# A change to a kernel

A Trainium2 kernel in raw Bass. Each change is traced through the code before it is run; then its result is given, and at the end why.

## The inputs

The reference program's inputs, by name, type and shape:

~~~text
L0_attn_x: float32 [4, 1024, 128]
L0_attn_log_A_diag: float32 [128, 16]
L0_attn_B_w: float32 [16, 128]
L0_attn_C_w: float32 [128, 16]
L0_attn_D_vec: float32 [128]
L0_ffn_ln1_w: float32 [128]
L0_ffn_ln1_b: float32 [128]
L0_ffn_ln2_w: float32 [128]
L0_ffn_ln2_b: float32 [128]
L0_ffn_conv_w: float32 [128, 1, 3]
L0_ffn_attn_w: float32 [128, 384]
L0_ffn_proj_w: float32 [128, 128]
L0_ffn_router_w: float32 [128, 4]
L0_ffn_expert_wv: float32 [4, 128, 1024]
L0_ffn_expert_proj: float32 [4, 512, 128]
~~~

## The kernel

This version passes the check below. Parts that the changes do not touch are left out, as marked.

~~~python
from contextlib import ExitStack
import numpy as np
import concourse.bass as bass
from concourse import mybir
F32 = mybir.dt.float32
BF16 = mybir.dt.bfloat16
U32 = mybir.dt.uint32
ALU = mybir.AluOpType
ACT = mybir.ActivationFunctionType
AX_X = mybir.AxisListType.X
P = 128
NB = 4
T = 1024
D = 128
S = 16
CH = 8
# ... lines 17 to 19 left out
HG = 4
KT = T // P
NE = 4
DFF = 512
FT = DFF // P
EPS = 1e-5
TILES = NB * KT + NE
REGION = NB * T + P
ROWS = NE * REGION + NE * P
DI = D + 1
# ... lines 30 to 37 left out
C_DS = C_SIN + T
C_DD = C_DS + S
C_PU = C_DD + 8
C_PI = C_PU + 1
C_CM = C_PI + CH
C_ONE = C_CM + CH
C_LOW = C_ONE + P
C_K = C_LOW + P
C_TI = C_K + NB * KT
C_ER = C_TI + TILES
C_P = C_ER + NE
C_ID = C_P + 1
# ... lines 50 to 79 left out
class Chain:
    def __init__(self, eng, sem):
        self.eng, self.sem, self.base, self.n = eng, sem, 0, 0
# ... lines 83 to 87 left out
    def link(self, ins):
        self.done(ins)
        self.sync()
# ... lines 91 to 109 left out
def place(n, heads, i):
    at = heads.index(i)
    per = 4 if n == 128 else 2 if n == 256 else 1
    return at // per, (at % per) * n
def layer_kernel(nc, const, x, log_a, b_w, c_w, d_vec, ln1_w, ln1_b, ln2_w, ln2_b, conv_w,
                 attn_w, proj_w, router_w, expert_wv, expert_proj, out):
    ctx = ExitStack()
    with ctx:
        def sb(name, shape, dt=F32):
            return ctx.enter_context(nc.sbuf_tensor(name, shape, dt))
        def sem(name):
            return ctx.enter_context(nc.semaphore(name))
        cst = sb("cst", [P, C_COS])
        small = sb("small", [P, C_ALL - C_DS])
        def con(at, n):
            return small[:, at - C_DS:at - C_DS + n]
# ... lines 126 to 131 left out
        w_proj = sb("w_proj", [P, D])
        w_router = sb("w_router", [P, NE])
        vecs = sb("vecs", [P, 8])
        x1 = sb("x1", [P, NB, CH, D])
        v_all = sb("v_all", [P, NB, KT, NH, VC])
        o_all = sb("o_all", [P, NB, KT, D])
        eps_t = sb("eps_t", [P, 1])
        ones = sb("ones", [32, P])
        zero3 = sb("zero3", [3, T], BF16)
        region = nc.sbuf_base + 64 - nc.sbuf_base % 64
# ... lines 142 to 184 left out
        cG = ra("cG", [P, G])
        pu = ra("pu", [P, P])
        pi = ra("pi", [P, CH, D])
# ... lines 188 to 195 stand in the diff
        mx = [rb(f"mx{n}", [P, 4, KT]) for n in range(2)]
        mxb = [rb(f"mxb{n}", [P, 4, 4]) for n in range(2)]
        m_neg = rb("m_neg", [32, P])
        m_res = rb("m_res", [32, P])
        m_part = [rb(f"m_part{j}", [32, P], BF16) for j in range(3)]
# ... lines 201 to 226 stand in the diff
        tiles_e = rc("tiles_e", [P, NE])
        cum_e = rc("cum_e", [P, NE])
        jump_e = rc("jump_e", [P, NE])
# ... lines 230 to 232 left out
        tile_expert = rc("tile_expert", [P, TILES], U32)
# ... lines 234 to 243 left out
        ps = ctx.enter_context(nc.psum_tensor("ps", [P, 8, 512], F32))
        def banks(a, n):
            return ps[:, a:a + n, :].rearrange("p a c -> p (a c)")
        q_parts = nc.dram_tensor("q_parts", (NB, NH, 3, HD, T), BF16, kind="Internal").ap()
        k_parts = nc.dram_tensor("k_parts", (NB, NH, 3, HD, T), BF16, kind="Internal").ap()
        h_sorted = nc.dram_tensor("h_sorted", (ROWS, DI), F32, kind="Internal").ap()
# ... lines 250 to 254 left out
        s_experts = sem("experts_loaded")
# ... lines 256 to 288 left out
        s_stage = [sem(f"slot_staged{g}") for g in range(HG)]
# ... lines 290 to 292 left out
        s_mr = sem("max_reduced")
# ... lines 294 to 298 left out
        s_es = sem("exp_scores_ready")
        s_ex = sem("exp_done")
        s_pv = sem("unit_weighted")
# ... lines 302 to 325 stand in the diff
        s_ysc = sem("expert_out_released")
        s_id = sem("token_numbers_kept")
        s_aT = sem("activations_transposed")
# ... lines 329 to 341 left out
        s_res = [sem(f"result_ready{u}") for u in range(2)]
        s_out = [sem(f"result_stored{u}") for u in range(2)]
        block = ctx.enter_context(nc.Block())
# ... lines 345 to 355 stand in the diff
            return 4 * (k - slot) + 16
        @block.sync
        def _(sp):
            for dst, src in (
# ... lines 360 to 364 left out
            ):
                sp.dma_start(dst, src).then_inc(s_params, 16)
# ... lines 367 to 377 left out
            ):
                sp.dma_start(dst, src).then_inc(s_weights, 16)
# ... lines 380 to 393 left out
            def stage(b, g):
                q_g = q_parts[b].rearrange("h j d t -> (j d) h t")[:, 4 * g:4 * g + 4, :]
                k_g = k_parts[b].rearrange("h j d t -> (j d) h t")[:, 4 * g:4 * g + 4, :]
                for i in range(3):
                    sp.dma_start(qs[g][24 * i:24 * i + 24, :, :], q_g).then_inc(s_stage[g], 16)
                    for j in range(3):
                        at = 24 * i + 8 * j
                        sp.dma_start(ks[g][at:at + 8, :, :], k_g[8 * i:8 * i + 8]).then_inc(s_stage[g], 16)
                sp.dma_start(qs[g][96:99, :, :], zero3[:, :].unsqueeze(1).broadcast_to([3, 4, T])
                             ).then_inc(s_stage[g], 16)
            def max_rows(n, g):
                sp.wait_ge(s_mp, n + 1)
                for j in range(3):
                    sp.dma_start(qs[g][96 + j:97 + j, :, :], m_part[j][:, :]).then_inc(s_mrow, 16)
            for g in range(HG):
                stage(0, g)
                if g == 1:
                    for e in range(NE):
                        sp.dma_start(w_exp[:, e, 0:2 * DFF], expert_wv[e]).then_inc(s_experts, 16)
                        sp.dma_start(w_exp[:, e, 2 * DFF:WE].rearrange("p (f d) -> p f d", d=D),
                                     expert_proj[e].rearrange("(f p) d -> p f d", p=P)
                                     ).then_inc(s_experts, 16)
            for g in range(HG):
                if g >= 1:
                    max_rows(g - 1, g - 1)
                if g >= 2:
                    sp.wait_ge(s_es, NEU * (g - 1))
                    stage(1, g - 2)
            with sp.Fori(1, NB - 1) as b:
                for g in range(HG):
                    max_rows(4 * b + g - 1, (g + 3) % 4)
                    sp.wait_ge(s_es, NEU * (4 * b + g - 1))
                    stage(b + 1 if g >= 2 else b, (g + 2) % 4)
            for g in range(HG):
                n = 4 * (NB - 1) + g
                max_rows(n - 1, (g + 3) % 4)
                if g < 2:
                    sp.wait_ge(s_es, NEU * (n - 1))
# ... lines 432 to 438 left out
            for u in range(2):
                sp.wait_ge(s_scat[u], 16 * 2 * CH)
            sp.wait_ge(s_tail, 16 * NE)
            def load_tile(k, slot, wait=True):
# ... lines 443 to 446 left out
                sp.dma_start(h_row[slot][:, :], h_sorted[bass.ds(row, P), :]).then_inc(s_hrow[slot], 16)
# ... lines 448 to 461 left out
            with sp.Fori(0, 2) as i:
                for u in range(2):
                    sp.wait_ge(s_res[u], i + 1 + RES_CREDIT)
                    sp.dma_start(out_v[2 * i + u], zz[u][:, :, 0:D]).then_inc(s_out[u], 16)
            for u in range(2):
                sp.wait_ge(s_out[u], 32 + OUT_CREDIT)
        @block.tensor
        def _(pe):
            mm = nc.tensor.matmul
            def tp(out_, in_, k=P):
                return nc.tensor.transpose(out_, in_, ident[0:k, 0:k])
            pe.sem_inc(s_mr, MR_CREDIT)
            pe.sem_inc(s_ex, EX_CREDIT)
            for u in range(2):
# ... lines 476 to 483 stand in the diff
            tp(ps[:, 1, 0:P], a_rep[:, :, :].rearrange("d j s -> d (j s)"))
            tp(ps[:, 1, P:2 * P], c_rep[:, :, :].rearrange("d j s -> d (j s)"))
            tp(ps[:, 2, 0:G], lg_g[:, :], G)
            tp(ps[:, 2, G:2 * G], cw_g[:, :], G).then_inc(s_set_pe, 1)
# ... lines 488 to 553 left out
            def max_unit(n, b, g, idx):
# ... lines 555 to 558 left out
                pe.wait_ge(s_mr, NMU * n + idx - 1 + MR_CREDIT)
# ... lines 560 to 570 left out
            def exp_unit(n, g, idx):
# ... lines 572 to 575 left out
                pe.wait_ge(s_ex, NEU * n + idx - 1 + EX_CREDIT)
# ... lines 577 to 588 left out
                last.then_inc(s_es, 1)
            def weigh(n, par, idx):
# ... lines 591 to 595 left out
                pe.wait_ge(s_ex, NEU * n + idx + 1 + EX_CREDIT)
                for a, h in enumerate(heads):
                    last = mm(ps[VW * h:VW * h + VW, OBANK, q0 - 512 * half:512],
                              vs[par][:, j, h, :], pT[idx % 4][:, a * nq:(a + 1) * nq],
                              start=(j == 0), stop=(j == 4 * half + 3), skip_group_check=True)
                last.then_inc(s_pv, 1)
            def turn_max(n, par):
                pe.wait_ge(s_mg, n + 1)
                tp(ps[0:32, MISC, 0:P], mx[par][:, :, :].rearrange("p h t -> p (h t)")).then_inc(s_mt, 1)
            def turn_out(n, half):
                pe.wait_ge(s_oc, 2 * n + half + 1 + OC_CREDIT)
# ... lines 607 to 613 stand in the diff
                    while mn is not None and done_m < min(upto, NMU):
                        max_unit(mn, mb, mg, done_m)
                        done_m += 1
                weighed = 0
                for k in range(NEU):
                    if en is None:
# ... lines 620 to 625 stand in the diff
                    if k == 5:
                        if not first_exp:
                            pe.wait_ge(s_on, 2 * en)
                        if not last_exp:
                            turn_max(en + 1, (eg + 1) % 2)
                    if k == 14:
                        if not last_exp:
                            pe.wait_ge(s_mn, en + 2)
                        turn_out(en, 0)
                    while k - weighed >= 2:
                        weigh(en, eg % 2, weighed)
                        weighed += 1
                if en is None:
                    maxima(4)
                    if mn > 0:
                        turn_max(mn - 1, (mg + 1) % 2)
                    maxima(NMU)
                else:
                    while weighed < NEU:
                        weigh(en, eg % 2, weighed)
                        weighed += 1
            step(0, 0, 0, None, None)
            step(1, 0, 1, None, None)
            step(2, 0, 2, 0, 0, first_exp=True)
            step(3, 0, 3, 1, 1)
# ... lines 651 to 694 stand in the diff
            def turn_tile(k, s4):
                pe.wait_ge(s_hrow[s4], tile_turn(k, s4))
                if not isinstance(k, int) or k > 0:
                    pe.wait_ge(s_hTt, k)
                tp(ps[:, HBANK, 0:P], h_row[s4][:, 0:D]).then_inc(s_tT, 1)
# ... lines 700 to 714 left out
            def down(k, s2, first=False):
# ... lines 716 to 719 left out
                for f in range(FT):
                    at = 2 * DFF + f * D
# ... lines 722 to 746 left out
        def _(act):
            A = nc.scalar.activation
            for k in range(2):
                act.sem_inc(s_stored[k], STORED_CREDIT)
            act.sem_inc(s_pv, PV_CREDIT)
            act.sem_inc(s_ot, OT_CREDIT)
            act.wait_ge(s_params, 16 * 8)
            A(lg_d[:, :], lg_d[:, :], ACT.Exp)
            A(lg_g[:, :], lg_g[:, :], ACT.Exp).then_inc(s_set_act, 1)
            act.wait_ge(s_set_dve, 2)
            A(pu[:, :], aT[:, :], ACT.Exp, scale=small[:, C_PU - C_DS:C_PU - C_DS + 1])
            for r in range(CH):
                at = C_PI - C_DS + r
# ... lines 760 to 764 left out
            with act.Fori(0, 2) as i:
                for u in range(2):
                    act.wait_ge(s_xtr[u], i + 1)
                    A(xT[u][:, 0:4, :], ps[:, 4 * u, :].rearrange("p (r c) -> p r c", c=P),
                      ACT.Copy).then_inc(s_xTa[u], 1)
                for m in range(2):
                    for u in range(2):
                        act.wait_ge(s_var[u], 2 * i + m + 1)
                        src = mv[u][:, :, 1] if m == 0 else sc[u][:, 3, :]
                        A(sc[u][:, 4 * m, :], src, ACT.Sqrt, bias=eps_t[:, 0:1]).then_inc(s_sd[u], 1)
# ... lines 775 to 782 left out
                for k in range(2):
                    for u in range(2):
# ... lines 785 to 787 left out
                        A(part[k][0][:, :], tq[k][:, :], ACT.Copy).then_inc(s_cast1[k], 1)
                        act.wait_ge(s_rest1[k], m + 1)
                        A(part[k][1][:, :], tr[k][:, :], ACT.Copy).then_inc(s_cast2[k], 1)
# ... lines 791 to 796 left out
            def negate_max(n, first=False):
# ... lines 798 to 800 left out
                A(m_neg[:, :], ps[0:32, 5, 0:P], ACT.Copy, scale=-1.0).then_inc(s_mn, 1)
            def copy_out(n, half):
                units = HALF0 if half == 0 else NEU
# ... lines 804 to 810 stand in the diff
                    pair = 2 * (k % 2)
                    w = nq * len(heads)
                    if nq == 384:
                        src = ps[:, pair:pair + 2, 0:nq]
                        dst = pT[k % 4][:, 0:w].rearrange("p (h q) -> p h q", h=2)
                    else:
# ... lines 817 to 822 stand in the diff
                        negate_max(max_n)
                copy_out(n, 1)
            negate_max(0, first=True)
            exps(0, 1)
            exps(1, 2)
# ... lines 828 to 847 stand in the diff
                    act.wait_ge(s_gv, 2 * (k - 1))
                A(hT_t[s2][:, :], ps[:, 6, 0:P], ACT.Identity, scale=vecs[:, 2:3], bias=vecs[:, 3:4]
                  ).then_inc(s_hTt, 1)
            def silu(k, s2, first=False):
# ... lines 852 to 854 left out
                A(gate[s2][:, :], ps[:, 2 * s2, :], ACT.Silu).then_inc(s_sg, 1)
# ... lines 856 to 873 left out
                work(TILES - 4 + j, j)
            silu(TILES - 1, 1)
            activations_turned(TILES - 2, 0)
# ... lines 877 to 884 stand in the diff
            chain = Chain(dve, s_dve)
            for k in range(2):
                dve.sem_inc(s_cast3[k], CAST3_CREDIT)
            def merge_halves(to, stats, tmp):
                m0, m1, v0, v1 = (stats[:, :, c] for c in (1, 4, 2, 5))
                V.tensor_tensor(tmp[:, 0, :], m0, m1, ALU.add)
                V.tensor_tensor(tmp[:, 1, :], m0, m1, ALU.subtract)
                chain.link(V.tensor_tensor(tmp[:, 2, :], v0, v1, ALU.add))
                V.tensor_scalar(to[:, :, 0], tmp[:, 0, :], 0.5, None, ALU.mult)
                chain.link(V.scalar_tensor_tensor(out=tmp[:, 3, :], in0=tmp[:, 1, :], scalar=0.25,
                                                  in1=tmp[:, 1, :], op0=ALU.mult, op1=ALU.mult))
                return V.scalar_tensor_tensor(out=to[:, :, 1], in0=tmp[:, 2, :], scalar=1.0 / D,
                                              in1=tmp[:, 3, :], op0=ALU.mult, op1=ALU.add)
# ... lines 898 to 912 left out
            V.tensor_tensor(diag_d[:, :], diag_d[:, :], ident, ALU.add).then_inc(s_set_dve, 1)
# ... lines 914 to 929 left out
            for r in range(CH):
                at = C_CM - C_DS + r
# ... lines 932 to 937 left out
            base = chain.n
            with dve.Fori(0, 2) as i:
# ... lines 940 to 971 left out
                for u in range(2):
                    dve.wait_ge(s_hT[u], i + 1)
                    for k in range(3):
                        if k == 0:
                            ins = V.tensor_scalar(hc[u][:, :], hT[u][:, 0:T], vecs[:, 4:5], None, ALU.mult)
                        else:
                            ins = V.scalar_tensor_tensor(out=hc[u][:, :], in0=hT[u][:, k:T + k],
# ... lines 979 to 1003 left out
            def reduce_unit(n, par, idx):
                t, k0, nk, heads, chunk = MAXU[idx]
                dve.wait_ge(s_ms, NMU * n + idx + 1)
# ... lines 1007 to 1009 left out
                V.tensor_reduce(dst, ps[:, 6 + idx % 2, 0:m * nk].rearrange("p (h k) -> p h k", h=m),
                                AX_X, ALU.max).then_inc(s_mr, 1)
            def combine(n, par):
                dve.wait_ge(s_mr, NMU * (n + 1) + MR_CREDIT)
                V.tensor_tensor(mx[par][:, :, 4:8], mx[par][:, :, 4:8], mxb[par][:, :, :], ALU.max
                                ).then_inc(s_mg, 1)
            def normalise(n, b, eg, half):
                dve.wait_ge(s_ot, 2 * n + half + 1 + OT_CREDIT)
                o = ps[:, 5, :].rearrange("p (t h d) -> p t h d", t=4, h=4)
                chain.link(V.reciprocal(rden[half][:, :, :], o[:, :, :, HD]))
                dst = o_all[:, b, 4 * half:4 * half + 4, 32 * eg:32 * eg + 32].rearrange(
                    "p t (h d) -> p t h d", d=HD)
                V.tensor_tensor(dst, o[:, :, :, 0:HD], rden[half][:, :, :].unsqueeze(3).broadcast_to([P, 4, 4, HD]),
                                ALU.mult).then_inc(s_on, 1)
            def step(mn, mg, en, eb, eg, pb, first_exp=False):
                if mn is not None:
                    for idx in range(NMU):
                        if idx == 0 and en is not None:
                            dve.wait_ge(s_mt, mn - 1)
                        reduce_unit(mn, mg % 2, idx)
                        if idx == 8 and en is not None and not first_exp:
                            normalise(en - 1, pb, (eg - 1) % 4, 1)
                        if idx == 32 and en is not None:
                            normalise(en, eb, eg, 0)
                    combine(mn, mg % 2)
                else:
                    normalise(en - 1, pb, (eg - 1) % 4, 1)
                    normalise(en, eb, eg, 0)
# ... lines 1038 to 1042 left out
            base = chain.base + chain.n
            with dve.Fori(1, NB) as b:
                chain.base, chain.n = base + B_CHAIN * (b - 1), 0
                for g in range(HG):
                    step(4 * b + g, g, 4 * b + g - 2, b - 1 if g < 2 else b, (g + 2) % 4,
# ... lines 1048 to 1126 stand in the diff
            V.tensor_scalar(jump_e[:, :], tiles_e[:, :], -float(P), float(REGION), ALU.mult, ALU.add)
            chain.link(V.tensor_tensor(past[:, :, :], con(C_TI, TILES).unsqueeze(2).broadcast_to([P, TILES, NE]),
                                       cum_e[:, :].unsqueeze(1).broadcast_to([P, TILES, NE]), ALU.is_ge))
            chain.link(V.tensor_tensor(past_j[:, :, :], past[:, :, :],
                                       jump_e[:, :].unsqueeze(1).broadcast_to([P, TILES, NE]), ALU.mult))
            V.tensor_reduce(tile_f[:, 0, :], past[:, :, :], AX_X, ALU.add)
            chain.link(V.tensor_reduce(tile_f[:, 1, :], past_j[:, :, :], AX_X, ALU.add))
            V.tensor_scalar(tile_expert[:, :], tile_f[:, 0, :], float(NE - 1), None, ALU.min)
            V.scalar_tensor_tensor(out=tile_row[:, :], in0=con(C_TI, TILES), scalar=float(P), in1=tile_f[:, 1, :],
                                   op0=ALU.mult, op1=ALU.add).then_inc(s_plan, 1)
# ... lines 1137 to 1143 left out
            def keep_numbers(k, s4, first=False):
# ... lines 1145 to 1147 left out
                V.tensor_copy(y_id[s4][:, :], h_row[s4][:, D:DI].bitcast(U32)).then_inc(s_id, 1)
# ... lines 1149 to 1158 left out
            with dve.Fori(2, TILES // 4) as m:
                for j in range(4):
                    weigh_values(4 * m + j, j % 2)
                    keep_numbers(4 * m + j, j)
# ... lines 1163 to 1170 stand in the diff
                chain.base, chain.n = base + F_CHAIN * i, 0
                for u in range(2):
                    dve.wait_ge(s_yg[u], 16 * (i + 1))
                    dve.wait_ge(s_res[u], i + RES_CREDIT)
                    V.tensor_tensor(x2[u][:, :, :], yg[:, 2 * i + u, :, :], x1[:, 2 * i + u, :, :], ALU.add
# ... lines 1176 to 1193 stand in the diff
            pool.wait_ge(s_weights, 16 * 10)
            for k in range(2):
                w = w_qkv[:, k * D:(k + 1) * D].rearrange("c (h a d) -> c h a d", a=2, d=HD // 2)
                r = w_rot[:, k * D:(k + 1) * D].rearrange("c (h a d) -> c h a d", a=2, d=HD // 2)
                G_.tensor_copy(r[:, :, 0, :], w[:, :, 1, :])
                G_.tensor_copy(r[:, :, 1, :], w[:, :, 0, :])
# ... lines 1200 to 1203 left out
            G_.memset(decay[:, :, 0:1], 0.0).then_inc(s_set_pool, 1)
            with pool.Fori(0, 2) as i:
# ... lines 1206 to 1210 left out
                for k in range(2):
                    for u in range(2):
                        m = 2 * i + u
                        pool.wait_ge(s_rope[u], 2 * i + k + 1 + ROPE_CREDIT)
                        G_.tensor_tensor(tq[k][:, :], tq[k][:, :], tr[k][:, :], ALU.add).then_inc(s_sum[k], 1)
# ... lines 1216 to 1230 left out
            G_.memset(vs[1][:, :, :, :].rearrange("p t h c -> p (t h c)"), 0.0).then_inc(s_clear, 1)
# ... lines 1232 to 1236 left out
            def max_parts(n, first=False):
# ... lines 1238 to 1240 left out
                G_.tensor_tensor(m_part[0][:, :], m_neg[:, :], ones[:, :], ALU.mult).then_inc(s_mpc, 1)
                pool.wait_ge(s_mpc, 3 * n + 1)
                G_.tensor_tensor(m_res[:, :], m_neg[:, :], m_part[0][:, :], ALU.subtract).then_inc(s_mpc, 1)
                pool.wait_ge(s_mpc, 3 * n + 2)
                G_.tensor_tensor(m_part[1][:, :], m_res[:, :], ones[:, :], ALU.mult).then_inc(s_mpc, 1)
                pool.wait_ge(s_mpc, 3 * n + 3)
                G_.tensor_tensor(m_part[2][:, :], m_res[:, :], m_part[1][:, :], ALU.subtract).then_inc(s_mp, 1)
            values(0, 0, 0)
            values(1, 0, 1)
            for g in range(HG):
                if g >= 2:
                    pool.wait_ge(s_pv, NEU * (g - 1) + PV_CREDIT)
                    values(g, 0, g)
                max_parts(g, first=(g == 0))
            with pool.Fori(1, NB) as b:
                for g in range(HG):
                    n = 4 * b + g
# ... lines 1258 to 1287 stand in the diff
                pool.sem_inc(s_ysc, 1)
                G_.indirect_dma_start(out=y_rows, out_offset=bass.IndirectOffsetOnAxis(ap=y_id[s4][:, 0:1], axis=0),
                                      in_=y_row[s4][:, :], in_offset=None).then_inc(s_yst[s4], 16)
            with pool.Fori(0, TILES // 4) as m:
# ... lines 1292 to 1297 left out
def kernel(**inputs):
# ... lines 1299 to 1304 left out
    for name, a in [("constants", constants())] + [(n, inputs[n]) for n in _INS]:
        a = _np.ascontiguousarray(a)
        arrays[f"in_{name}_dram"] = a
        args.append(nc.dram_tensor(f"in_{name}_dram", a.shape, _mybir.dt.from_np(a.dtype), kind="ExternalInput").ap())
    for i, (shape, dtype) in enumerate(_OUTS):
        dt = _mybir.dt.from_np(_np.dtype(dtype))
        args.append(nc.dram_tensor(f"out_{i}_dram", shape, dt, kind="ExternalOutput").ap())
# ... lines 1312 to 1314 left out
~~~

## The check

Each version is built for the chip and then run in the instruction-level simulator with its race detector on. The run must end, and the outputs must be finite and agree with the reference within bounds. A version can fail by a data race, a semaphore race, a deadlock, NaN or inf, wrong values, a read of memory that it has not written, or a refusal by the build. The simulator fills memory that was never written with NaN and refuses most reads of bytes that still belong to an earlier tile.

## Change 1, to the kernel above

~~~diff
--- before.py
+++ after.py
@@ -188,8 +188,10 @@
         ph = ra("ph", [P, CH, G])
         phc = ra("phc", [P, CH, G])
         rb = Region()
-        qs = [rb(f"qs{g}", [P, 4, T], BF16) for g in range(HG)]
-        ks = [rb(f"ks{g}", [P, 4, T], BF16) for g in range(HG)]
+        qs, ks = [], []
+        for g in range(HG):
+            qs.append(rb(f"qs{g}", [P, 4, T], BF16))
+            ks.append(rb(f"ks{g}", [P, 4, T], BF16))
         vs = [rb(f"vs{g}", [P, KT, 4, VW]) for g in range(2)]
         pT = [rb(f"pT{n}", [P, T]) for n in range(4)]
         oT = [rb(f"oT{n}", [P, 512]) for n in range(2)]
@@ -201,26 +203,25 @@
         rden = [rb(f"rden{n}", [P, 4, 4]) for n in range(2)]
         w_exp = rb("w_exp", [P, NE, WE])
         rc = Region()
-        o_in = [rc(f"o_in{u}", [P, KT, D]) for u in range(2)]
-        ocT = [rc(f"ocT{u}", [P, P, CH]) for u in range(2)]
+        turned_c = [rc(f"turned_c{u}", [P, T]) for u in range(2)]
         x2 = [rc(f"x2{u}", [P, CH, D]) for u in range(2)]
         zz = [rc(f"zz{u}", [P, CH, DI]) for u in range(2)]
-        h2T = [rc(f"h2T{u}", [P, CH, P]) for u in range(2)]
         stc = [rc(f"stc{u}", [P, CH, 6]) for u in range(2)]
         mvc = [rc(f"mvc{u}", [P, CH, 2]) for u in range(2)]
         hvc = [rc(f"hvc{u}", [P, 4, CH]) for u in range(2)]
-        scc = [rc(f"scc{u}", [P, 4, CH]) for u in range(2)]
-        lmax = [rc(f"lmax{u}", [P, CH]) for u in range(2)]
-        pick = [rc(f"pick{u}", [P, CH, NE]) for u in range(2)]
-        left = [rc(f"left{u}", [P, CH]) for u in range(2)]
-        rowc = [rc(f"rowc{u}", [P, NE]) for u in range(2)]
-        incl = [rc(f"incl{u}", [P, CH, NE]) for u in range(2)]
-        offs = [rc(f"offs{u}", [P, NE]) for u in range(2)]
-        rank = [rc(f"rank{u}", [P, CH]) for u in range(2)]
+        scc = [rc(f"scc{u}", [P, 2, CH]) for u in range(2)]
+        lmax = rc("lmax", [P, CH])
+        pick = rc("pick", [P, CH, NE])
+        left = rc("left", [P, CH])
+        rowc = rc("rowc", [P, NE])
+        incl = rc("incl", [P, CH, NE])
+        offs = rc("offs", [P, NE])
+        last_row = rc("last_row", [P, NE])
+        rank = rc("rank", [P, CH])
         count = rc("count", [P, NE])
         zero8 = rc("zero8", [P, CH])
         dest = rc("dest", [P, NB, CH], U32)
-        dest_now = [rc(f"dest_now{u}", [P, CH], U32) for u in range(2)]
+        assert rc.at <= region + 4 * 4 * T * 2
         tail = rc("tail", [P, NE], U32)
         zrow = rc("zrow", [P, 2 * NE, DI])
         above = rc("above", [P, NE, NB * KT])
@@ -302,24 +303,23 @@
         s_oc = sem("half_copied")
         s_ot = sem("half_transposed")
         s_on = sem("half_normalised")
-        s_oin = [sem(f"o_staged{u}") for u in range(2)]
-        s_otr = [sem(f"o_transposed{u}") for u in range(2)]
-        s_oca = [sem(f"ocT_copied{u}") for u in range(2)]
-        s_pj = [sem(f"projected{u}") for u in range(2)]
-        s_x2 = [sem(f"x2_ready{u}") for u in range(2)]
-        s_acc = [sem(f"acc_started{u}") for u in range(2)]
-        s_varc = [sem(f"variance2_ready{u}") for u in range(2)]
-        s_sdc = [sem(f"deviation2_ready{u}") for u in range(2)]
-        s_zz = [sem(f"zz_ready{u}") for u in range(2)]
-        s_zt = [sem(f"zz_transposed{u}") for u in range(2)]
-        s_h2 = [sem(f"h2T_ready{u}") for u in range(2)]
-        s_lg = [sem(f"logits_ready{u}") for u in range(2)]
-        s_pk = [sem(f"experts_picked{u}") for u in range(2)]
-        s_rc = [sem(f"rows_counted{u}") for u in range(2)]
-        s_rp = [sem(f"ranks_ready{u}") for u in range(2)]
-        s_dest = [sem(f"rows_chosen{u}") for u in range(2)]
+        s_otr = sem("o_transposed")
+        s_oca = sem("o_turned")
+        s_pj = sem("projected")
+        s_x2 = sem("x2_ready")
+        s_acc = sem("x1_x2_summed")
+        s_varc = sem("variance2_ready")
+        s_sdc = sem("deviation2_ready")
+        s_zz = sem("zz_ready")
+        s_zt = sem("zz_transposed")
+        s_h2 = sem("h2_turned")
+        s_lg = sem("logits_ready")
+        s_rc = sem("rows_counted")
+        s_rp = sem("ranks_ready")
+        s_dest = sem("rows_chosen")
+        s_varf = [sem(f"variance3_ready{u}") for u in range(2)]
+        s_sdf = [sem(f"deviation3_ready{u}") for u in range(2)]
         s_scat = [sem(f"tokens_scattered{u}") for u in range(2)]
-        s_zfree = [sem(f"zz_free{u}") for u in range(2)]
         s_plan = sem("tiles_planned")
         s_tail = sem("tails_cleared")
         s_zrow = sem("zeros_ready")
@@ -345,11 +345,17 @@
         VC_CREDIT = ROPE_CREDIT = CAST3_CREDIT = 1
         STORED_CREDIT = 16
         MR_CREDIT, EX_CREDIT, PV_CREDIT, OC_CREDIT, OT_CREDIT = 2, 2, 4, 1, 2
-        OTR_CREDIT, OUT_CREDIT, ZFREE_CREDIT, PK_CREDIT, RES_CREDIT = 1, 16, 1, 1, 1
+        OUT_CREDIT, RES_CREDIT = 16, 1
         NMU, NEU = len(MAXU), len(EXPU)
         STAGE = 16 * 13
         MROW = 16 * 3
         HALF0 = sum(1 for e in EXPU if e[0] == 0)
+        AT_O = (0, 6, 20, 43)
+        AT_P = (3, 17, 31, 44)
+        AT_Z = (10, 24, 38, 45)
+        AT_L = (13, 27, 41, 46)
+        AT_R = (15, 29, 42, 47)
+        AT_END = 52
         def tile_turn(k, slot):
             if isinstance(k, int):
                 return 16 * (k // 4 + 1)
@@ -476,8 +482,6 @@
                 pe.sem_inc(s_vc[u], VC_CREDIT)
                 pe.sem_inc(s_rope[u], ROPE_CREDIT)
             pe.sem_inc(s_oc, OC_CREDIT)
-            for u in range(2):
-                pe.sem_inc(s_rp[u], PK_CREDIT)
             pe.wait_ge(s_params, 16 * 8)
             tp(ps[:, 0, 0:S], bw_s[:, :], S).then_inc(s_set_pe, 1)
             pe.wait_ge(s_set_dve, 1)
@@ -607,7 +611,57 @@
                 for t in range(4):
                     last = tp(ps[:, MISC, t * P:(t + 1) * P], oT[half][:, t * P:(t + 1) * P])
                 last.then_inc(s_ot, 1)
-            def step(mn, mb, mg, en, eg, first_exp=False, last_exp=False):
+            def beside(at):
+                for b in range(NB):
+                    if at == AT_O[b]:
+                        turn_o(b)
+                    if at == AT_P[b]:
+                        project(b)
+                    if at == AT_Z[b]:
+                        turn_normal(b)
+                    if at == AT_L[b]:
+                        logits(b)
+                    if at == AT_R[b]:
+                        count_before(b)
+            def turn_o(b):
+                pe.wait_ge(s_on, 2 * 4 * (b + 1))
+                if b == 0:
+                    pe.wait_ge(s_mr, NMU * 4 * NB + MR_CREDIT)
+                elif b < NB - 1:
+                    pe.wait_ge(s_x2, b)
+                else:
+                    pe.wait_ge(s_dest, b)
+                for t in range(KT):
+                    last = tp(ps[:, 6 + t // 4, (t % 4) * P:(t % 4 + 1) * P], o_all[:, b, t, :])
+                last.then_inc(s_otr, 1)
+            def project(b):
+                pe.wait_ge(s_oca, b + 1)
+                if b > 0:
+                    pe.wait_ge(s_dest, b)
+                oc = turned_c[b % 2][:, :].rearrange("c (p r) -> c p r", r=CH)
+                for r in range(CH):
+                    last = mm(ps[:, 6 + r // 4, (r % 4) * P:(r % 4 + 1) * P], oc[:, :, r], w_proj[:, :],
+                              start=(r % 4 == 0), stop=True, skip_group_check=True)
+                last.then_inc(s_pj, 1)
+            def turn_normal(b):
+                pe.wait_ge(s_zz, b + 1)
+                if b < 2:
+                    pe.wait_ge(s_oca, b + 2)
+                for r in range(CH):
+                    last = tp(ps[:, 6 + r // 4, (r % 4) * P:(r % 4 + 1) * P], zz[b % 2][:, r, 0:D])
+                last.then_inc(s_zt, 1)
+            def logits(b):
+                pe.wait_ge(s_h2, b + 1)
+                for r in range(CH):
+                    last = mm(ps[:, 6, r * NE:(r + 1) * NE], turned_c[b % 2][:, r * P:(r + 1) * P],
+                              w_router[:, :], start=(r == 0), stop=True, skip_group_check=True)
+                last.then_inc(s_lg, 1)
+            def count_before(b):
+                pe.wait_ge(s_rc, b + 1)
+                mm(ps[:, 7, 0:NE], con(C_LOW, P), rowc[:, :], start=True, stop=True, skip_group_check=True)
+                mm(ps[:, 7, NE:2 * NE], con(C_ONE, P), rowc[:, :], start=False, stop=True,
+                   skip_group_check=True).then_inc(s_rp, 1)
+            def step(mn, mb, mg, en, eg, first_exp=False, last_exp=False, at=None):
                 done_m = 0
                 def maxima(upto):
                     nonlocal done_m
@@ -620,6 +674,8 @@
                         break
                     exp_unit(en, eg, k)
                     maxima((k + 1) * NMU // NEU)
+                    if at is not None:
+                        beside(at + k)
                     if k == 2 and not first_exp:
                         pe.wait_ge(s_on, 2 * en - 1)
                         turn_out(en - 1, 1)
@@ -651,44 +707,15 @@
             with pe.Fori(1, NB) as b:
                 for g in range(HG):
                     step(4 * b + g, b, g, 4 * b + g - 2, (g + 2) % 4)
-            step(None, None, None, 4 * NB - 2, 2)
-            step(None, None, None, 4 * NB - 1, 3, last_exp=True)
+            step(None, None, None, 4 * NB - 2, 2, at=0)
+            step(None, None, None, 4 * NB - 1, 3, last_exp=True, at=NEU)
             pe.wait_ge(s_on, 2 * 4 * NB - 1)
             turn_out(4 * NB - 1, 1)
+            for at in range(2 * NEU, AT_END):
+                beside(at)
+            pe.wait_ge(s_experts, 16 * 2 * NE)
             pe.wait_ge(s_on, 2 * 4 * NB)
-            pe.wait_ge(s_experts, 16 * 2 * NE)
-            with pe.Fori(0, 2) as i:
-                for u in range(2):
-                    pe.wait_ge(s_oin[u], i + 1)
-                    for t in range(KT):
-                        last = tp(ps[:, 4 * u + t // 4, (t % 4) * P:(t % 4 + 1) * P], o_in[u][:, t, :])
-                    last.then_inc(s_otr[u], 1)
-                for u in range(2):
-                    pe.wait_ge(s_oca[u], i + 1)
-                    for r in range(CH):
-                        last = mm(ps[:, 4 * u + 2 + r // 4, (r % 4) * P:(r % 4 + 1) * P],
-                                  ocT[u][:, :, r], w_proj[:, :], start=(r % 4 == 0), stop=True,
-                                  skip_group_check=True)
-                    last.then_inc(s_pj[u], 1)
-                for u in range(2):
-                    pe.wait_ge(s_zz[u], i + 1)
-                    for r in range(CH):
-                        last = tp(ps[:, 4 * u + r // 4, (r % 4) * P:(r % 4 + 1) * P], zz[u][:, r, 0:D])
-                    last.then_inc(s_zt[u], 1)
-                for u in range(2):
-                    pe.wait_ge(s_h2[u], i + 1)
-                    for r in range(CH):
-                        last = mm(ps[:, 4 * u + 2, r * NE:(r + 1) * NE], h2T[u][:, r, :], w_router[:, :],
-                                  start=(r == 0), stop=True, skip_group_check=True)
-                    last.then_inc(s_lg[u], 1)
-                for u in range(2):
-                    pe.wait_ge(s_rc[u], i + 1)
-                    mm(ps[:, 4 * u + 3, 0:NE], con(C_LOW, P), rowc[u][:, :], start=True, stop=True,
-                       skip_group_check=True)
-                    mm(ps[:, 4 * u + 3, NE:2 * NE], con(C_ONE, P), rowc[u][:, :], start=False, stop=True,
-                       skip_group_check=True).then_inc(s_rp[u], 1)
-            for u in range(2):
-                pe.wait_ge(s_dest[u], 2)
+            pe.wait_ge(s_dest, NB)
             HBANK, YBANK = 6, 7
             def expert(k):
                 return pe.value_load(tile_expert[0:1, bass.ds(k, 1)], min_val=0, max_val=NE - 1)
@@ -804,7 +831,23 @@
                 act.wait_ge(s_pv, NEU * n + units + PV_CREDIT)
                 act.wait_ge(s_ot, 2 * n + half - 1 + OT_CREDIT)
                 A(oT[half][:, :], ps[:, 4, :], ACT.Copy).then_inc(s_oc, 1)
-            def exps(n, max_n):
+            def beside(at):
+                for b in range(NB):
+                    if at == AT_O[b] + 1:
+                        if b == 0:
+                            act.wait_ge(s_es, NEU * (4 * NB - 2))
+                        act.wait_ge(s_otr, b + 1)
+                        if b > 1:
+                            act.wait_ge(s_lg, b - 1)
+                        A(turned_c[b % 2][:, :], banks(6, 2), ACT.Copy).then_inc(s_oca, 1)
+                    if at == AT_P[b] + 4:
+                        act.wait_ge(s_varc, b + 1)
+                        A(scc[b % 2][:, 0, :], mvc[b % 2][:, :, 1], ACT.Sqrt, bias=eps_t[:, 0:1]).then_inc(s_sdc, 1)
+                    if at == AT_Z[b] + 1 + 3 * (b == 3):
+                        act.wait_ge(s_zt, b + 1)
+                        A(turned_c[b % 2][:, :], banks(6, 2), ACT.Identity, scale=vecs[:, 2:3],
+                          bias=vecs[:, 3:4]).then_inc(s_h2, 1)
+            def exps(n, max_n, at=None):
                 for k, (half, j, q0, nq, heads) in enumerate(EXPU):
                     act.wait_ge(s_es, NEU * n + k + 1)
                     act.wait_ge(s_pv, NEU * n + k - 3 + PV_CREDIT)
@@ -817,6 +860,8 @@
                         src = banks(pair, 2)[:, 0:w]
                         dst = pT[k % 4][:, 0:w]
                     A(dst, src, ACT.Exp, scale=SCALE).then_inc(s_ex, 1)
+                    if at is not None:
+                        beside(at + k)
                     if k == HALF0 + 1:
                         copy_out(n, 0)
                     if k == 8 and max_n is not None:
@@ -828,20 +873,10 @@
             with act.Fori(1, NB) as b:
                 for g in range(HG):
                     exps(4 * b + g - 2, 4 * b + g - 1)
-            exps(4 * NB - 2, 4 * NB - 1)
-            exps(4 * NB - 1, None)
-            with act.Fori(0, 2) as i:
-                for u in range(2):
-                    act.wait_ge(s_otr[u], i + 1 + OTR_CREDIT)
-                    A(ocT[u][:, :, :].rearrange("c p r -> c (p r)"), banks(4 * u, 2), ACT.Copy
-                      ).then_inc(s_oca[u], 1)
-                for u in range(2):
-                    act.wait_ge(s_varc[u], i + 1)
-                    A(scc[u][:, 0, :], mvc[u][:, :, 1], ACT.Sqrt, bias=eps_t[:, 0:1]).then_inc(s_sdc[u], 1)
-                for u in range(2):
-                    act.wait_ge(s_zt[u], i + 1)
-                    A(h2T[u][:, :, :].rearrange("c r p -> c (r p)"), banks(4 * u, 2), ACT.Identity,
-                      scale=vecs[:, 2:3], bias=vecs[:, 3:4]).then_inc(s_h2[u], 1)
+            exps(4 * NB - 2, None, at=0)
+            exps(4 * NB - 1, None, at=NEU)
+            for at in range(2 * NEU, AT_END):
+                beside(at)
             def turned(k, s2, first=False):
                 act.wait_ge(s_tT, k + 1)
                 if not first:
@@ -877,8 +912,8 @@
             activations_turned(TILES - 1, 1)
             with act.Fori(0, 2) as i:
                 for u in range(2):
-                    act.wait_ge(s_varc[u], 2 + i + 1)
-                    A(scc[u][:, 0, :], mvc[u][:, :, 1], ACT.Sqrt, bias=eps_t[:, 0:1]).then_inc(s_sdc[u], 1)
+                    act.wait_ge(s_varf[u], i + 1)
+                    A(scc[u][:, 0, :], mvc[u][:, :, 1], ACT.Sqrt, bias=eps_t[:, 0:1]).then_inc(s_sdf[u], 1)
         @block.vector
         def _(dve):
             V = nc.vector
@@ -1048,79 +1083,83 @@
                          b - 1 if g < 3 else b)
                 assert chain.n == B_CHAIN, chain.n
             chain.base, chain.n = base + B_CHAIN * (NB - 1), 0
-            step(None, None, 4 * NB - 2, NB - 1, 2, NB - 1)
-            step(None, None, 4 * NB - 1, NB - 1, 3, NB - 1)
-            normalise(4 * NB - 1, NB - 1, 3, 1)
-            def moments(u, src):
+            def moments(u, signal):
                 for r in range(CH):
-                    last = V.bn_stats(stc[u][:, r, :], src(r))
+                    last = V.bn_stats(stc[u][:, r, :], x2[u][:, r, :])
                 chain.link(last)
-                merge_halves(mvc[u], stc[u], hvc[u]).then_inc(s_varc[u], 1)
-            def normal(u, src, turn, signal):
-                dve.wait_ge(s_sdc[u], turn)
-                dve.wait_ge(s_varc[u], turn)
+                merge_halves(mvc[u], stc[u], hvc[u]).then_inc(signal, 1)
+            def normal(u, signal):
                 chain.link(V.reciprocal(scc[u][:, 1, :], scc[u][:, 0, :]))
                 for r in range(CH):
-                    last = V.tensor_scalar(zz[u][:, r, 0:D], src(r), mvc[u][:, r, 0:1],
+                    last = V.tensor_scalar(zz[u][:, r, 0:D], x2[u][:, r, :], mvc[u][:, r, 0:1],
                                            scc[u][:, 1, r:r + 1], ALU.subtract, ALU.mult)
                 last.then_inc(signal, 1)
-            V.memset(zero8[:, :], 0.0)
+            def add_and_normalise(b):
+                u = b % 2
+                dve.wait_ge(s_pj, b + 1)
+                if b == 0:
+                    V.memset(zero8[:, :], 0.0)
+                    V.memset(count[:, :], 0.0)
+                if b > 1:
+                    dve.wait_ge(s_acc, b - 1)
+                chain.link(V.tensor_tensor(x2[u][:, :, :], x1[:, b, :, :],
+                                           banks(6, 2).rearrange("p (r d) -> p r d", d=D), ALU.add))
+                dve.sem_inc(s_x2, 1)
+                moments(u, s_varc)
+                if b > 1:
+                    dve.wait_ge(s_scat[u], 16 * CH * (b // 2))
+                V.tensor_copy(zz[u][:, :, D:DI].bitcast(U32),
+                              con(C_ID + b * CH, CH).unsqueeze(2))
+                dve.wait_ge(s_sdc, b + 1)
+                dve.wait_ge(s_varc, b + 1)
+                normal(u, s_zz)
+            def pick_experts(b):
+                dve.wait_ge(s_lg, b + 1)
+                lg = ps[:, 6, 0:CH * NE].rearrange("p (r e) -> p r e", e=NE)
+                chain.link(V.tensor_reduce(lmax[:, :], lg, AX_X, ALU.max))
+                chain.link(V.tensor_tensor(pick[:, :, :], lg, lmax[:, :].unsqueeze(2).broadcast_to([P, CH, NE]),
+                                           ALU.is_ge))
+                chain.link(V.tensor_scalar(left[:, :], pick[:, :, 0], -1.0, 1.0, ALU.mult, ALU.add))
+                for e in range(1, NE):
+                    chain.link(V.tensor_tensor(pick[:, :, e], pick[:, :, e], left[:, :], ALU.mult))
+                    if e < NE - 1:
+                        chain.link(V.tensor_tensor(left[:, :], left[:, :], pick[:, :, e], ALU.subtract))
+                V.tensor_reduce(rowc[:, :], pick[:, :, :].rearrange("p r e -> p e r"), AX_X, ALU.add
+                                ).then_inc(s_rc, 1)
+                for e in range(NE):
+                    last = V.tensor_tensor_scan(incl[:, :, e], pick[:, :, e], zero8[:, :], 0.0, ALU.add, ALU.add)
+                chain.link(last)
+            def choose_rows(b):
+                dve.wait_ge(s_rp, b + 1)
+                chain.link(V.tensor_tensor(offs[:, :], ps[:, 7, 0:NE], count[:, :], ALU.add))
+                V.tensor_tensor(count[:, :], ps[:, 7, NE:2 * NE], count[:, :], ALU.add)
+                chain.link(V.tensor_tensor(offs[:, :], offs[:, :], con(C_ER, NE), ALU.add))
+                chain.link(V.tensor_tensor(incl[:, :, :], incl[:, :, :],
+                                           offs[:, :].unsqueeze(1).broadcast_to([P, CH, NE]), ALU.add))
+                chain.link(V.tensor_tensor(incl[:, :, :], incl[:, :, :], pick[:, :, :], ALU.mult))
+                chain.link(V.tensor_reduce(rank[:, :], incl[:, :, :], AX_X, ALU.add))
+                V.tensor_copy(dest[:, b, :], rank[:, :]).then_inc(s_dest, 1)
+            for at in range(AT_END):
+                n = 4 * NB - 2 + at // NEU
+                if at in (2, NEU + 2, 2 * NEU):
+                    normalise(n - 1, NB - 1, (n - 1) % 4, 1)
+                if at in (14, NEU + 14):
+                    normalise(n, NB - 1, n % 4, 0)
+                for b in range(NB):
+                    if at == AT_P[b]:
+                        add_and_normalise(b)
+                    if at == AT_L[b]:
+                        pick_experts(b)
+                    if at == AT_R[b]:
+                        choose_rows(b)
             chain.link(V.memset(zrow[:, :, :], 0.0))
             V.tensor_copy(zrow[:, :, D:DI].bitcast(U32), con(C_IDZ, 2 * NE).unsqueeze(2)).then_inc(s_zrow, 1)
-            chain.link(V.memset(count[:, :], 0.0))
-            C_CHAIN = 36
-            base = chain.base + chain.n
-            with dve.Fori(0, 2) as i:
-                chain.base, chain.n = base + C_CHAIN * i, 0
-                for u in range(2):
-                    dve.wait_ge(s_pj[u], i + 1)
-                    V.tensor_tensor(x2[u][:, :, :], x1[:, 2 * i + u, :, :],
-                                    banks(4 * u + 2, 2).rearrange("p (r d) -> p r d", d=D), ALU.add
-                                    ).then_inc(s_x2[u], 1)
-                for u in range(2):
-                    dve.wait_ge(s_x2[u], i + 1)
-                    moments(u, lambda r: x2[u][:, r, :])
-                for u in range(2):
-                    dve.wait_ge(s_zfree[u], i + ZFREE_CREDIT)
-                    V.tensor_copy(zz[u][:, :, D:DI].bitcast(U32), con(C_ID, NB * CH).rearrange(
-                        "p (b r o) -> p b r o", r=CH, o=1)[:, 2 * i + u, :, :])
-                    normal(u, lambda r: x2[u][:, r, :], i + 1, s_zz[u])
-                for u in range(2):
-                    dve.wait_ge(s_lg[u], i + 1)
-                    lg = ps[:, 4 * u + 2, 0:CH * NE].rearrange("p (r e) -> p r e", e=NE)
-                    pk = pick[u]
-                    chain.link(V.tensor_reduce(lmax[u][:, :], lg, AX_X, ALU.max))
-                    chain.link(V.tensor_tensor(pk[:, :, :], lg, lmax[u][:, :].unsqueeze(2).broadcast_to([P, CH, NE]),
-                                               ALU.is_ge))
-                    chain.link(V.tensor_scalar(left[u][:, :], pk[:, :, 0], -1.0, 1.0, ALU.mult, ALU.add))
-                    for e in range(1, NE):
-                        chain.link(V.tensor_tensor(pk[:, :, e], pk[:, :, e], left[u][:, :], ALU.mult))
-                        if e < NE - 1:
-                            chain.link(V.tensor_tensor(left[u][:, :], left[u][:, :], pk[:, :, e], ALU.subtract))
-                    V.tensor_reduce(rowc[u][:, :], pk[:, :, :].rearrange("p r e -> p e r"), AX_X, ALU.add
-                                    ).then_inc(s_rc[u], 1)
-                    for e in range(NE):
-                        last = V.tensor_tensor_scan(incl[u][:, :, e], pk[:, :, e], zero8[:, :], 0.0, ALU.add, ALU.add)
-                    chain.link(last)
-                for u in range(2):
-                    dve.wait_ge(s_rp[u], i + 1 + PK_CREDIT)
-                    chain.link(V.tensor_tensor(offs[u][:, :], ps[:, 4 * u + 3, 0:NE], count[:, :], ALU.add))
-                    V.tensor_tensor(count[:, :], ps[:, 4 * u + 3, NE:2 * NE], count[:, :], ALU.add)
-                    chain.link(V.tensor_tensor(offs[u][:, :], offs[u][:, :], con(C_ER, NE), ALU.add))
-                    chain.link(V.tensor_tensor(incl[u][:, :, :], incl[u][:, :, :],
-                                               offs[u][:, :].unsqueeze(1).broadcast_to([P, CH, NE]), ALU.add))
-                    chain.link(V.tensor_tensor(incl[u][:, :, :], incl[u][:, :, :], pick[u][:, :, :], ALU.mult))
-                    chain.link(V.tensor_reduce(rank[u][:, :], incl[u][:, :, :], AX_X, ALU.add))
-                    V.tensor_copy(dest[:, 2 * i + u, :], rank[u][:, :])
-                    V.tensor_copy(dest_now[u][:, :], rank[u][:, :]).then_inc(s_dest[u], 1)
-                assert chain.n == C_CHAIN, chain.n
-            chain.base, chain.n = base + 2 * C_CHAIN, 0
             V.tensor_tensor(above[:, :, :], count[:, :].unsqueeze(2).broadcast_to([P, NE, NB * KT]),
                             con(C_K, NB * KT).unsqueeze(1).broadcast_to([P, NE, NB * KT]), ALU.is_gt)
-            chain.link(V.tensor_scalar(offs[0][:, :], count[:, :], con(C_P, 1), None, ALU.add))
+            chain.link(V.tensor_scalar(offs[:, :], count[:, :], con(C_P, 1), None, ALU.add))
             V.tensor_reduce(tiles_e[:, :], above[:, :, :], AX_X, ALU.add)
-            chain.link(V.tensor_tensor(offs[1][:, :], offs[0][:, :], con(C_ER, NE), ALU.add))
-            chain.link(V.tensor_scalar(tail[:, :], offs[1][:, :], 1.0, None, ALU.add))
+            chain.link(V.tensor_tensor(last_row[:, :], offs[:, :], con(C_ER, NE), ALU.add))
+            chain.link(V.tensor_scalar(tail[:, :], last_row[:, :], 1.0, None, ALU.add))
             chain.link(V.tensor_copy(cum_e[:, :], tiles_e[:, :]))
             for e in range(1, NE):
                 chain.link(V.tensor_tensor(cum_e[:, e:e + 1], cum_e[:, e:e + 1], cum_e[:, e - 1:e], ALU.add))
@@ -1163,8 +1202,7 @@
                     copy_y(4 * m + j - 2, (j + 2) % 4)
             copy_y(TILES - 2, 2)
             copy_y(TILES - 1, 3)
-            for u in range(2):
-                dve.wait_ge(s_acc[u], 2)
+            dve.wait_ge(s_acc, NB)
             F_CHAIN = 8
             base = chain.base + chain.n
             with dve.Fori(0, 2) as i:
@@ -1176,18 +1214,18 @@
                                     ).then_inc(s_fin[u], 1)
                 for u in range(2):
                     dve.wait_ge(s_fin[u], i + 1)
-                    moments(u, lambda r: x2[u][:, r, :])
+                    moments(u, s_varf[u])
                 for u in range(2):
                     dve.wait_ge(s_out[u], 16 * i + OUT_CREDIT)
-                    normal(u, lambda r: x2[u][:, r, :], 2 + i + 1, s_res[u])
+                    dve.wait_ge(s_sdf[u], i + 1)
+                    dve.wait_ge(s_varf[u], i + 1)
+                    normal(u, s_res[u])
                 assert chain.n == F_CHAIN, chain.n
         @block.gpsimd
         def _(pool):
             G_ = nc.gpsimd
             for u in range(2):
-                pool.sem_inc(s_otr[u], OTR_CREDIT)
                 pool.sem_inc(s_out[u], OUT_CREDIT)
-                pool.sem_inc(s_zfree[u], ZFREE_CREDIT)
                 pool.sem_inc(s_res[u], RES_CREDIT)
             G_.memset(ones[:, :], 1.0).then_inc(s_pool, 1)
             G_.memset(v_all[:, :, :, :, :].rearrange("p b t h c -> p (b t h c)"), 1.0).then_inc(s_pool, 1)
@@ -1258,30 +1296,24 @@
                     pool.wait_ge(s_pv, NEU * (n - 1) + PV_CREDIT)
                     values(n, b, g)
                     max_parts(n)
-            with pool.Fori(0, 2) as i:
-                for u in range(2):
-                    pool.wait_ge(s_otr[u], i + OTR_CREDIT)
-                    pool.wait_ge(s_on, 2 * 4 * NB)
-                    G_.tensor_copy(o_in[u][:, :, :], o_all[:, 2 * i + u, :, :]).then_inc(s_oin[u], 1)
-                for u in range(2):
-                    pool.wait_ge(s_x2[u], i + 1)
-                    pool.wait_ge(s_on, 2 * 4 * NB)
-                    G_.tensor_tensor(x1[:, 2 * i + u, :, :], x1[:, 2 * i + u, :, :], x2[u][:, :, :], ALU.add
-                                     ).then_inc(s_acc[u], 1)
-                for u in range(2):
-                    pool.wait_ge(s_on, 2 * 4 * NB)
-                    pool.wait_ge(s_dest[u], i + 1)
-                    for r in range(CH):
-                        G_.indirect_dma_start(
-                            out=h_sorted, out_offset=bass.IndirectOffsetOnAxis(ap=dest_now[u][:, r:r + 1], axis=0),
-                            in_=zz[u][:, r, :], in_offset=None).then_inc(s_scat[u], 16)
-                for u in range(2):
-                    pool.wait_ge(s_scat[u], 16 * CH * (i + 1))
-                    pool.sem_inc(s_zfree[u], 1)
+            for b in range(NB):
+                if b > 0:
+                    pool.wait_ge(s_x2, b)
+                    G_.tensor_tensor(x1[:, b - 1, :, :], x1[:, b - 1, :, :], x2[(b - 1) % 2][:, :, :], ALU.add
+                                     ).then_inc(s_acc, 1)
+                pool.wait_ge(s_dest, b + 1)
+                pool.wait_ge(s_zz, b + 1)
+                for r in range(CH):
+                    G_.indirect_dma_start(
+                        out=h_sorted, out_offset=bass.IndirectOffsetOnAxis(ap=dest[:, b, r:r + 1], axis=0),
+                        in_=zz[b % 2][:, r, :], in_offset=None).then_inc(s_scat[b % 2], 16)
             pool.wait_ge(s_plan, 1)
             for e in range(NE):
                 G_.indirect_dma_start(out=h_sorted, out_offset=bass.IndirectOffsetOnAxis(ap=tail[:, e:e + 1], axis=0),
                                       in_=zrow[:, e, :], in_offset=None).then_inc(s_tail, 16)
+            pool.wait_ge(s_x2, NB)
+            G_.tensor_tensor(x1[:, NB - 1, :, :], x1[:, NB - 1, :, :], x2[(NB - 1) % 2][:, :, :], ALU.add
+                             ).then_inc(s_acc, 1)
             def scatter_tile(k, s4):
                 pool.wait_ge(s_id, k + 1)
                 pool.wait_ge(s_yr, k + 1)
~~~

### Trace

1. The hunks, in order.
 - `qs`/`ks` are interleaved, so the first 32 KiB of `rb` becomes qs0, ks0, qs1, ks1.
 - `rc`: `o_in`, `ocT`, `h2T`, `dest_now` go; `turned_c` and `last_row` come; pick buffers become single; an assert bounds `rc.at`.
 - Semaphores: most tail pairs become single; `s_varf`, `s_sdf` come; `s_zfree`, `s_oin`, `s_pk` go.
 - Credits OTR, ZFREE, PK go; `AT_*` tables come.
 - PE: `beside` with `turn_o`, `project`, `turn_normal`, `logits`, `count_before` on banks 6 and 7; the tail loop goes.
 - ACT: `beside`, `exps(..., at=)`; the two final `exps` calls change their arguments.
 - DVE: the tail becomes the `AT_END` loop; the final pass uses `s_varf`/`s_sdf`.
 - Pool: the adds and scatters become a straight loop over `b`; the last add follows the tail scatters.

2. Space and aliasing. Is the assert met? turned_c takes 2 x 4096 = 8192, x2 8192, zz 2 x 8 x 129 x 4 = 8256, together 24640. The statistics, `scc`, pick buffers and `dest` add about 1.5 KiB, giving roughly 26 KiB against 4 x 8192 = 32768. Padding of some twenty small buffers cannot use 6 KiB at 64 bytes each. The assert holds.

3. When are qs0 to ks1 dead? Their last use is the scores of n = 13 (g = 1). ACT's first write to `turned_c` has `act.wait_ge(s_es, NEU * (4 * NB - 2))`, that is 14 groups of scores, n = 0 to 13. DVE's first `x2` write follows `s_pj`, which PE raises after `s_oca`, which ACT raises after that wait. Staging of b = 3 into slots 0 and 1 is issued at b = 2, g = 2 and 3 of the SP loop, and the scores of n = 12 and 13 consume it. This aliasing is ordered.

4. Banks 6 and 7. `turn_o(0)` waits `s_mr` for `NMU * 4 * NB + MR_CREDIT`, so every max unit has been reduced. `project(0)` waits `s_oca` 1, so ACT has read the turned o. `turn_o(1)` waits `s_x2` 1; `dve.sem_inc(s_x2, 1)` is a sequencer instruction, but it stands after `chain.link`, whose `sync` waits on the add. The Trainium skill's PSUM page warns that a trailing sequencer increment is no completion signal; here the wait on the engine-attached increment comes first. `turn_normal(0)` waits `s_oca` 2, so ACT has read bank pair 6 and 7 for b = 1. `logits(0)` waits `s_h2` 1. `project(1)` waits `s_dest` 1. No collision appears on these lines.

5. First trips by position. EXPU's printed users (`HALF0 + 1`, `k == 14`, `AT_O` reaching 43, `range(2 * NEU, AT_END)`) show that NEU exceeds 14. In the call for n = 14 PE therefore runs b = 0 at positions 0, 3, 10 and 13 and `turn_o(1)` at 6. ACT copies o at 1, takes the square root and the second copy at 7, and turns the normal at 11. DVE adds at 3 and picks at 13. `beside(at + k)` on ACT at 7 has b = 0 first, `s_varc` 1, which DVE's `moments` supplies without needing anything later from ACT. No cycle so far.

6. The edited ACT calls carry a second argument. The removed line is `exps(4 * NB - 2, 4 * NB - 1)`; the added line is `exps(4 * NB - 2, None, at=0)`. The body has `if k == 8 and max_n is not None` in front of `negate_max(max_n)`. Does anyone still negate the maxima of n = 15?
 - `negate_max(0, first=True)` covers 0.
 - `exps(0, 1)` and `exps(1, 2)` cover 1 and 2.
 - The loop `exps(4 * b + g - 2, 4 * b + g - 1)` with b = 1, g = 0 runs `exps(2, 3)`; a middle trip, b = 2, g = 1, runs `exps(7, 8)`; the last, b = 3, g = 3, runs `exps(13, 14)`. It covers 3 to 14.
 - The call for n = 14 covered 15 before the change, and now passes `None`. The call for n = 15 passes `None` as before.
 - The new `beside` on ACT has three branches: the copy to `turned_c`, the square root and the Identity. None writes `m_neg` or raises `s_mn`.
 So `negate_max` runs 15 times and its `.then_inc(s_mn, 1)` brings `s_mn` to 15.

7. Who waits for the sixteenth? In PE's `step`, at `k == 14`: `if not last_exp: pe.wait_ge(s_mn, en + 2)`. For `step(None, None, None, 4 * NB - 2, 2, at=0)` en is 14 and `last_exp` is False, so the wait is for 16. Could a credit offset this? Check the first trip: en = 0 waits for 2, and by then `negate_max(0)` and `negate_max(1)` give exactly 2. The credit list names MR, EX, PV, OC, OT, OUT, RES and others, with no constant for `s_mn`. In the passing code the total is 16 and the last wait is 16, which agrees without credit.

8. Consequences. PE stops at n = 14, k = 14. It has issued `exp_unit` for k up to 14 and `beside` through position 14. DVE at position 14 waits in `normalise(14, ..., 0)` for an `s_ot` increment that only `turn_out(14, 0)` makes, placed after the PE wait. ACT in `exps(14)` soon needs `s_es` beyond what PE has produced. A second chain depends on the same missing negation: `max_parts(15)` on Pool consumes `m_neg`, SP's `max_rows(15, 3)` waits `s_mp` for 16, and the scores of n = 15 need those rows. Pool's own wait lines at its head are left out, but PE's wait alone suffices.

9. Remaining places. `turn_max(15, 1)` at k = 5 of the n = 14 step still runs and raises `s_mt`, whose result nobody negates. `OTR` and `PK` credits are gone along with the waits that used them. `s_zfree` is replaced by DVE's `s_scat` wait of `16 * CH * (b // 2)`, 128 for b = 2 and 3, which matches eight scatters per slot. The final pass waits `s_varf[u]` and `s_sdf[u]` at i + 1, each raised once per trip. `add_and_normalise` for b > 1 waits `s_acc` b - 1, met by Pool's add of b - 2. These close, though execution never gets far enough to reach most of them.

10. Could a race come before the stop? Positions 0 to 13 touch banks 6 and 7, `turned_c`, `x2`, `zz` and the pick buffers, ordered as in steps 3 to 5. Bank 5 is used by `turn_max` after PE's `s_on` wait, as before. No earlier fault is visible. The missing sixteenth `s_mn` increment is certain on every schedule, so the forecast is a hang: PE waits at `s_mn >= 16` while the value stays at 15.

Verdict before the run: it deadlocks (chance of passing: 3 in 100).

### Result

The version deadlocked.

~~~text
DeadlockException: Deadlock detected!
simulate(): machine quiescent with 15 timeline(s) still parked — deadlock:
  The program has branches, so an instruction said to be still to come may never run.
  Core 0: PL is stuck at I-8393 (RegisterAlu, just before kernel.py:1279): maxima_negated (Sem172) is 15 and must be >= 16. Everything found on this core that adds to it has run;
~~~

## Trying a fix

Step 6 found it. The message shows PL needing `maxima_negated` at 16 while everything that adds to it has run and left it at 15; step 7 derives the same pair. The `None` in `exps(4 * NB - 2, None, at=0)` is the fault, so `4 * NB - 1` must return there.

~~~diff
--- before.py
+++ after.py
@@ -874,5 +874,5 @@
                 for g in range(HG):
                     exps(4 * b + g - 2, 4 * b + g - 1)
-            exps(4 * NB - 2, None, at=0)
+            exps(4 * NB - 2, 4 * NB - 1, at=0)
             exps(4 * NB - 1, None, at=NEU)
             for at in range(2 * NEU, AT_END):
~~~

ACT negates the sixteenth maximum at k = 8, after PE's `turn_max(15, 1)` at k = 5 and before PE's wait at k = 14, so the count reaches 16 for PE and Pool. ACT's tail work at positions 1 and 7 needs PE and DVE only up to position 7, so no cycle arises. The space total is unchanged. What remains is a fault among the later positions, banks 6 and 7 or the aliased buffers that the hang hid. Chance of passing: 90 in 100.

The patched version passed the check.

The pass confirms that the restored argument was all that stopped this version: the sixteenth negation cures the hang, brings back only a call that the kernel made before the change, and gives up no part of the tail work that the change moved. The later positions, banks 6 and 7 and the aliased buffers now hold under the check; the patched version was not run on a chip. Of "step 7 derives the same pair", only the 16 is step 7's; "to 15" stands in step 6. That the negation follows `turn_max(15, 1)` rests on left-out lines of `negate_max`.

## Why change 1 failed

The rule comes from the code and the message: a wait whose threshold exceeds all increments never ends. Before the change, the group-14 call passed `4 * NB - 1` and so supplied the last negation.

The restored argument also fills `m_neg` for group 15; a credit on `s_mn` would raise only the count. A chip would hang too (not run), since the Trainium skill's page on debugging hangs lists unsatisfiable semaphore waits as a cause.

The trace in hindsight. Steps 6 and 7 decided it, and both hold. The result settles step 7's question about a credit: there is none on `s_mn`.

Step 8 named PE's wait as sufficient and Pool's as a second chain with its head left out; the message prints Pool's and does not name PE.

Step 4 closed `dve.sem_inc(s_x2, 1)` on `chain.link`, whose `sync` body is left out. The patched version keeps that increment as it is and passes, so the check finds no fault in it.

To carry over. When a pipelined call with a "next item" argument is edited to host extra work, recount what that argument triggered: add up the semaphore's increments over prologue, loop and epilogue, and compare them with the last wait.
